# A change to a kernel

A Trainium2 kernel in raw Bass. Each change is traced through the code before it is run; then its result is given, and at the end why.

## The inputs

From the reference program:

~~~python
kernel_name = 'mk_decoder_preln_d1_seqx_r8_85ac7c'
~~~

The reference program's inputs, by name, type and shape:

~~~text
x: float32 [4, 256, 128]
ctx_1024: float32 [4, 1601, 128]
mask_Bx1xSxS2_ff0: float32 [4, 1, 256, 1601]
L0_attn_w_qkv: float32 [3072, 128]
L0_attn_w_proj: float32 [128, 1024]
L0_attn_b_proj: float32 [128]
L0_xattn_wo_w: float32 [128, 128]
L0_xattn_wo_b: float32 [128]
L0_ffn_Wgate: float32 [128, 8]
L0_ffn_bgate: float32 [8]
L0_ffn_W1: float32 [8, 128, 256]
L0_ffn_b1: float32 [8, 256]
L0_ffn_W2: float32 [8, 128, 256]
L0_ffn_b2: float32 [8, 256]
L0_ffn_Wg: float32 [8, 256, 256]
L0_ffn_bg: float32 [8, 256]
L0_ffn_Wl: float32 [8, 256, 256]
L0_ffn_bl: float32 [8, 256]
L0_ffn_W3: float32 [8, 256, 128]
L0_ffn_b3: float32 [8, 128]
~~~

## The kernel

This version passes the check below. Parts that the changes do not touch are left out, as marked.

~~~python
import concourse.bass as bass
from concourse import mybir
from contextlib import ExitStack
F32 = mybir.dt.float32
BF16 = mybir.dt.bfloat16
I16 = mybir.dt.int16
I32 = mybir.dt.int32
U32 = mybir.dt.uint32
ALU = mybir.AluOpType
ACT = mybir.ActivationFunctionType
AX = mybir.AxisListType
B, S, D = 4, 256, 128
T = B * S
NT = T // 128
S2 = 1601
KT = (S2 + 127) // 128
KFULL = S2 // 128
KTAIL = S2 - KFULL * 128
H, DH = 16, 64
HP = H // 2
# ... lines 21 to 29 left out
OUT_TILES = ((0, S // 128), (S // 128, NT - S // 128), (NT - S // 128, NT))
FFN_TILES = ((0, NT - S // 128), (NT - S // 128, NT))
NBLK = 2 * T // 128 + NE - 1
ROWS = NE * T + (NE - 1) * 128
ROW = D + 2
AHEAD = (3 * S * 2 - NE * 127 + 127) // 128
PADS = ROWS // 128
# ... lines 37 to 44 left out
CHUNK = 512
# ... lines 46 to 48 left out
UNITS = tuple(range(TAIL_AT)) + (KT - 1,) + tuple(range(TAIL_AT, KT - 1))
# ... lines 50 to 83 left out
SLOT = slot_table()
# ... lines 85 to 89 left out
class Chain:
    def __init__(self, eng, sem):
        self.eng, self.sem, self.base, self.n = eng, sem, 0, 0
    def step(self, ins):
        self.n += 1
        ins.then_inc(self.sem, 1)
        self.eng.wait_ge(self.sem, self.base + self.n)
# ... lines 97 to 99 left out
    def join(self):
        self.eng.wait_ge(self.sem, self.base + self.n)
# ... lines 102 to 106 left out
def wait(eng, semaphore, value):
    if not isinstance(value, int) or value > 0:
        eng.wait_ge(semaphore, value)
def settle(eng, tally, i):
    if not isinstance(i, int):
        eng.sem_inc(tally, 1)
# ... lines 113 to 115 left out
def repeat(eng, count, body):
    body(0)
    with eng.Fori(1, count - 1) as i:
        body(i)
    body(count - 1)
def decoder_layer(nc, x, ctx_in, mask, w_qkv, w_proj, b_proj, wo_w, wo_b, Wgate, bgate,
                  W1, b1, W2, b2, Wg, bg, Wl, bl, W3, b3, out):
    stack = ExitStack()
    with stack:
        def sb(name, shape, dt=F32):
            return stack.enter_context(nc.sbuf_tensor(name, shape, dt))
        def sem(name):
            return stack.enter_context(nc.semaphore(name))
        ident = sb("ident", [128, 128])
# ... lines 130 to 138 left out
        xnT = sb("xnT", [128, T])
# ... lines 140 to 146 left out
        woT = sb("woT", [128, D])
# ... lines 148 to 162 left out
        mask_hi = sb("mask_hi", [128, 8])
# ... lines 164 to 168 left out
        xo = sb("xo", [128, D])
# ... lines 170 to 192 left out
        VCOLS = H * VW + 32 - VW
        region_b = sb("region_b", [128, 2 * S2 + KT * D + KT * VCOLS + HP * S])
        at = 0
        def cut(region, size):
            nonlocal at
            at += size
            return region[:, at - size:at]
# ... lines 200 to 206 stand in the diff
        pickw = cut(region_b, 2 * NT * NE).rearrange("p (k t e) -> p k t e", k=2, t=NT)
        gidf = cut(region_b, NT * 8).rearrange("p (t e) -> p t e", t=NT)
        place = cut(region_b, NT * NE).rearrange("p (t e) -> p t e", t=NT)
        slotf = cut(region_b, 2 * NT).rearrange("p (k t) -> p k t", k=2)
        over = cut(region_b, NE * NE).rearrange("p (e i) -> p e i", e=NE)
        past = cut(region_b, NBLK * NE).rearrange("p (j e) -> p j e", e=NE)
        nblocks = cut(region_b, NE)
        ends = cut(region_b, NE)
        leaps = cut(region_b, NE)
        tablef = cut(region_b, 2 * NBLK).rearrange("p (k j) -> p k j", k=2)
        assert at <= 2 * S2 + KT * D + KT * VCOLS + HP * S
# ... lines 218 to 228 stand in the diff
        kf = cut(region_p, T)
        vf = cut(region_p, T).rearrange("p (t e) -> p t e", t=NT)
# ... lines 231 to 237 left out
        assert at <= 8 * S2
        at = 0
        mask_odd = cut(region_p, 2 * S2).rearrange("p (u k) -> p u k", u=2)
        pT = cut(region_p, 2 * 3 * CHUNK).rearrange("p (u c) -> p u c", u=2)
        v_odd = cut(region_p, KT * (H * VW + 32 - VW)).rearrange("p (t c) -> p t c", t=KT)
        xoT = cut(region_p, HG * S).rearrange("p (g q) -> p g q", g=HG)
# ... lines 244 to 248 left out
        at = 8 * S2 - 1024
# ... lines 250 to 255 left out
        at = 0
# ... lines 257 to 269 left out
        at = 0
        w12 = cut(region_k, NE * 2 * FF)
        w3_sb = cut(region_k, NE * 2 * D)
        assert at <= 4 * S2
        region_g = sb("region_g", [128, HP * T])
        oT = region_g[:, :].rearrange("p (h t) -> p h t", h=HP)
        at = 0
        wgl = cut(region_g, NE * 2 * 2 * FF)
        assert at == HP * T
        at = 0
        qnat_123 = cut(region_g, 6 * HP * 64).bitcast(BF16).rearrange("p (t h r) -> p t h r", t=6, h=HP)
        qstack = (qstack_01[:, 0, :, :], qstack_01[:, 1, :, :], qstack_2, qstack_3)
        pair = [stack.enter_context(nc.psum_tensor(f"pair{i}", [128, 1024], F32)) for i in range(4)]
        st_bank = (pair[2][:, 0:512], pair[2][:, 512:1024], pair[3][:, 0:512])
        any_row = pair[3][0:1, 384:512]
        out_home = (pair[2][:, 0:256], pair[2][:, 512:1024], pair[3][:, 0:256])
# ... lines 286 to 306 stand in the diff
        dispatched = [sem("dispatched_ahead"), sem("dispatched_last")]
        xblk_loaded = [sem(f"xblk_loaded_{u}") for u in range(RING_X)]
# ... lines 309 to 315 left out
        ident_made = sem("ident_made")
        iota_made = sem("iota_made")
        wproj_T = sem("wproj_T")
        wpT_made = sem("wpT_made")
# ... lines 320 to 327 stand in the diff
        xn_T = sem("xn_T")
        xnT_made = sem("xnT_made")
# ... lines 330 to 332 left out
        qkv_rounded = sem("qkv_rounded")
# ... lines 334 to 352 left out
        ones_made = sem("ones_made")
        probe_made = sem("probe_made")
# ... lines 355 to 365 left out
        v_moved = sem("v_moved")
# ... lines 367 to 401 left out
        block = stack.enter_context(nc.Block())
        x_tiles = x.rearrange("b (t p) d -> p (b t) d", p=128)
# ... lines 404 to 415 stand in the diff
            for u in range(RING_Y):
                eng.wait_ge(ydisp_written[u], 16 * len(range(u, NBLK, RING_Y)))
            for k in range(2):
                eng.dma_start(ytok[:, k, tiles, :], y_tiles[k, :, tiles, :]).then_inc(ytok_loaded[half], 16)
        def half_store(eng, half):
            tiles = slice(half * NT // 2, (half + 1) * NT // 2)
            eng.wait_ge(y_added[half], 1)
            eng.dma_start(out_tiles[:, tiles, :], acc[:, tiles, :]).then_inc(out_written, 16)
        def half_add(eng, half, signal):
            tiles = slice(half * NT // 2, (half + 1) * NT // 2)
            eng.wait_ge(ytok_loaded[half], 32)
            eng.wait_ge(acc_made, 1)
            eng.tensor_tensor(acc[:, tiles, :], acc[:, tiles, :], ytok[:, 0, tiles, :], ALU.add).then_inc(signal, 1)
            eng.wait_ge(signal, 1)
            eng.tensor_tensor(acc[:, tiles, :], acc[:, tiles, :], ytok[:, 1, tiles, :], ALU.add).then_inc(y_added[half], 1)
# ... lines 431 to 435 left out
        @block.sync
        def _(sp):
# ... lines 438 to 445 stand in the diff
            sp.dma_start(bproj_bc[:, :], b_proj.partition_broadcast(128)).then_inc(small_loaded, 16)
            sp.dma_start(wob_bc[:, :], wo_b.partition_broadcast(128)).then_inc(small_loaded, 16)
# ... lines 448 to 483 stand in the diff
                sp.wait_ge(slot_done, SLOT["maxima", s] + 1)
                for a in range(2):
                    sp.dma_start(qstack[b][64 * a + SHIFT:64 * a + SROWS, 2 * g:2 * g + 2, :].rearrange("i j q -> i (j q)"),
# ... lines 487 to 489 left out
            sp.wait_ge(mclamp_made, 2 * B)
            for j in range(NBLK):
                if j in (0, AHEAD):
                    part = j // AHEAD
                    sp.wait_ge(table_made, 1 + part)
                    sp.wait_ge(dispatched[part], 32 * (FFN_TILES[part][1] - FFN_TILES[part][0]))
                row = sp.value_load(table[0:1, 0, j:j + 1], min_val=0, max_val=ROWS - 128)
                if j >= RING_X:
                    i = j - RING_X
                    sp.wait_ge(ydisp_written[i % RING_Y], 16 * (i // RING_Y + 1))
                sp.dma_start(xblk[:, j % RING_X, :], xdisp[bass.ds(row, 128), :]).then_inc(xblk_loaded[j % RING_X], 16)
            half_load(sp, 0)
            half_store(sp, 0)
            sp.wait_ge(out_written, 32)
        @block.gpsimd
        def _(pool):
            chain = Chain(pool, pool_step)
            chain.step(pool.memset(ident[:, :], 0.0))
            pool.affine_select(out=ident[:, :], in_=ident[:, :], compare_op=ALU.not_equal, fill=1.0, base=0,
                               pattern=[[-1, 128]], channel_multiplier=1).then_inc(ident_made, 1)
            pool.iota(iota_e[:, :], pattern=[[1, NE]], base=0, channel_multiplier=0,
                      allow_small_or_imprecise_dtypes=True).then_inc(iota_made, 1)
# ... lines 512 to 546 stand in the diff
            def pads_store(first, end):
                pool.dma_start(xdisp[first * 128:end * 128, 0:D + 1].rearrange("(n p) c -> p n c", p=128),
                               pad_row.unsqueeze(1).broadcast_to([128, end - first, D + 1])).then_inc(pads_written, 16)
# ... lines 550 to 554 left out
            for home, step, base in ((home_e, T, 0), (steps_128, 128, 0), (whole_128, 128, 128), (iota_j, 1, 0), (iota_row, 128, 0)):
                pool.iota(home[:, :], pattern=[[step, home.shape[1]]], base=base, channel_multiplier=0,
                          allow_small_or_imprecise_dtypes=True).then_inc(consts_made, 1)
# ... lines 558 to 577 stand in the diff
            pool.memset(qnat_0.rearrange("p t h (a r) -> p (t h) a r", a=2)[:, :, :, KROWS:64], 0.0).then_inc(qpads_made, 1)
            def mask_clamp(b, t):
# ... lines 580 to 582 left out
            def split_maxima(s):
# ... lines 584 to 587 left out
                src, rest = (home[:, s % 2, :].rearrange("p (a r) -> p a r", a=2) for home in (nmax, nrest))
                chain.step(pool.tensor_copy(part[:, :, 0, :], src))
                chain.step(pool.tensor_tensor(rest, src, part[:, :, 0, :], ALU.subtract))
                chain.step(pool.tensor_copy(part[:, :, 1, :], rest))
                chain.step(pool.tensor_tensor(rest, rest, part[:, :, 1, :], ALU.subtract))
                pool.tensor_copy(part[:, :, 2, :], rest).then_inc(nparts_made, 1)
            pool.wait_ge(proj_mm, len(OUT_TILES))
            pool.memset(qnat_123.rearrange("p t h (a r) -> p (t h) a r", a=2)[:, :, :, KROWS:64], 0.0).then_inc(qpads_made, 1)
            pool.wait_ge(xn_made, 1 + len(OUT_TILES))
# ... lines 597 to 601 left out
            chain.step(pool.tensor_tensor(xn_later, xn_later, rows_of(0), ALU.subtract))
# ... lines 603 to 605 left out
            chain.step(pool.tensor_tensor(xn_later, xn_later, rows_of(1), ALU.subtract))
# ... lines 607 to 609 left out
            split_maxima(0)
            pool.wait_ge(x1_made, len(OUT_TILES))
# ... lines 612 to 618 stand in the diff
                pool.dma_start(wgl.rearrange("p (r f) -> p r f", r=2 * NE)[:, :, n * FF:(n + 1) * FF],
                               w.rearrange("e (k p) f -> p (e k) f", p=128)).then_inc(experts_loaded, 16)
            for k in range(2):
                pool.iota(xrow[:, :, k, D + 1].bitcast(I32), pattern=[[128, NT]], base=k * T, channel_multiplier=1).then_inc(copies_made, 1)
            def experts_load():
                last = event_of(2 * KT * HG * (B - 1) - 1)
                pool.wait_ge(st_mm, last + 1)
                pool.wait_ge(xpv_mm, KT * HG * (B - 1))
                for n, w in enumerate((W1, W2)):
# ... lines 628 to 631 left out
                for n, v in enumerate((b1, b2, bg, bl)):
                    pool.dma_start(bias_bc.rearrange("p (e f) -> p e f", e=NE)[:, :, n * FF:(n + 1) * FF],
                                   v.partition_broadcast(128)).then_inc(experts_loaded, 16)
            for s in range(1, GROUPS):
# ... lines 636 to 638 left out
                b, g = divmod(s, HG)
                if 1 <= b < B - 1 and g == 0:
                    pool.wait_ge(st_mm, event_of(2 * KT * HG * b - 1) + 1)
                    for a in range(2):
                        keys_load(b + 1, a)
# ... lines 644 to 646 left out
                if b + 1 < B and g == 2:
                    if b:
                        pool.wait_ge(v_loaded, 32 * b)
                        pool.wait_ge(xpv_mm, KT * HG * b)
# ... lines 651 to 657 stand in the diff
                pool.tensor_copy(xrow[:, tiles, 1, 0:D], xrow[:, tiles, 0, 0:D]).then_inc(copies_made, 1)
                pool.wait_ge(copies_made, 3 + part)
                pool.wait_ge(slots_made, 1 + part)
                for t in range(*FFN_TILES[part]):
                    for k in range(2):
                        pool.indirect_dma_start(xdisp, bass.IndirectOffsetOnAxis(ap=slots[:, k, t:t + 1].bitcast(U32), axis=0),
# ... lines 664 to 667 left out
            for j in range(NBLK):
                pool.wait_ge(yblk_made, j + 1)
                pool.indirect_dma_start(ydisp, bass.IndirectOffsetOnAxis(ap=xblk[:, j % RING_X, D + 1:ROW].bitcast(U32), axis=0),
# ... lines 671 to 674 left out
        def _(pe):
            pe.wait_ge(ident_made, 1)
            pe.wait_ge(wproj_loaded, 16)
            wproj_nat = x1[:, :, :].rearrange("p t d -> p (t d)")
# ... lines 679 to 709 stand in the diff
            def project_qk(hp, c):
                if c == 0:
# ... lines 712 to 730 stand in the diff
                last.then_inc(qkv_mm, 1)
            def dots(hp, b):
# ... lines 733 to 736 left out
                for h in range(2):
                    rows = slice(64 * h, 64 * h + 64)
                    for t in range(2):
                        last = pe.matmul(pair[0][:, h * 512 + t * 256:h * 512 + (t + 1) * 256],
                                         qf[rows, b * S + t * 128:b * S + (t + 1) * 128],
                                         kf[rows, b * S:(b + 1) * S], start=True, stop=True)
# ... lines 743 to 748 stand in the diff
                    for t in range(2):
                        for k in range(2):
                            c = h * 512 + k * 256 + t * 128
                            a = (2 * h + t) * 256 + k * 128
                            last = pe.transpose(pair[1][:, c:c + 128], attn[:, b % 2, a:a + 128], ident[:, :])
                last.then_inc(attn_T, 1)
            def attn_values(hp, b):
                s = B * hp + b
# ... lines 757 to 762 stand in the diff
                        last = pe.matmul(pair[3][64 * h:64 * h + 64, 512:768], vf[:, 2 * b + k, 64 * h:64 * h + 64],
                                         attnT[:, h * 512 + k * 256:h * 512 + (k + 1) * 256],
# ... lines 765 to 778 stand in the diff
                    if b == 2 and not last:
                        project_v(hp + 1)
# ... lines 781 to 796 stand in the diff
                first, end = OUT_TILES[c]
                pe.wait_ge(o_made, B * (HP - 1) + end // 2)
                for i, t in enumerate(range(first, end)):
                    for n in range(HP):
# ... lines 801 to 807 stand in the diff
                if b == 0:
                    pe.wait_ge(qnat_made[0], 5)
# ... lines 810 to 814 left out
                for t in range(2):
                    for h in range(HP):
                        c = h * S + t * 128
                        last = pe.transpose(home[:, :].bitcast(BF16)[:, c:c + 128],
# ... lines 819 to 826 left out
            def chunks(p, masked):
                n, s, c, home = SLOT["chunks", p], p // KT, UNITS[p % KT], pair[SLOT["chunks", p] % 2]
# ... lines 829 to 835 left out
                def one(a, r, at, k0, size):
# ... lines 837 to 840 left out
                    if masked:
                        last = pe.matmul(out_, ident[:, :], masks[b % 2][:, q, k0:k0 + size], start=False, stop=True,
                                         skip_group_check=True)
# ... lines 844 to 863 left out
            def tile_scores(e, masked):
# ... lines 865 to 871 left out
                for j in range(2):
                    for n in halves(e):
                        (s, t), a = divmod(n // 2, KT), n % 2
                        b, g = divmod(s, HG)
                        rows = 128 if t < KFULL else KTAIL
# ... lines 877 to 887 left out
            def tile_values(m):
                s, t = divmod(m, KT)
                b, g = divmod(s, HG)
                rows = 128 if t < KFULL else KTAIL
                if t == 0:
                    wait(pe, xoT_made, s)
                    if g == 0:
                        pe.wait_ge(v_moved, 2 * (b + 1))
# ... lines 896 to 960 left out
            def ranks(part):
                first, end = FFN_TILES[part]
# ... lines 963 to 972 left out
            def totals(part):
                bank, end = total_bank[part], FFN_TILES[part][1]
# ... lines 975 to 1002 left out
            def block_T(j):
                pe.wait_ge(xblk_loaded[j % RING_X], 16 * (j // RING_X + 1))
                wait(pe, xblkT_made, j)
                pe.transpose(xT_bank, xblk[:, j % RING_X, 0:D], ident[:, :]).then_inc(xblk_T, 1)
# ... lines 1007 to 1062 left out
                if j == NBLK:
                    weights_transposes()
# ... lines 1065 to 1088 stand in the diff
                act.activation(wT[:, :], pair[3][:, 0:384], ACT.Copy).then_inc(wT_made, 1)
            def round_qkv(hp, c):
                act.wait_ge(qkv_mm, 3 * hp + c + 1)
                wait(act, qkv_made, 3 * hp + c - 2)
                act.activation(qkv16[:, c, :], qkv_home(hp, c)[:, :], ACT.Copy, scale=FXP * NUDGE, bias=-0.5).then_inc(qkv_rounded, 1)
            def round_dots(hp, b):
# ... lines 1095 to 1097 left out
                act.activation(dot16[:, b % 2, :], pair[0][:, :], ACT.Copy,
                               scale=NUDGE * DH ** -0.5 / FXP, bias=-0.5).then_inc(dots_rounded, 1)
            def exps(hp, b):
# ... lines 1101 to 1103 left out
                for k in range(4):
                    last = act.activation(expd[:, b % 2, k * 256:(k + 1) * 256], dotf[:, b % 2, k * 256:(k + 1) * 256],
                                          ACT.Exp, scale=1.0 / FXP, accum_out=esum[:, b % 2, k:k + 1])
                last.then_inc(exp_made, 1)
            def attn_move(hp, b):
                s = B * hp + b
                act.wait_ge(attn_T, s + 1)
# ... lines 1111 to 1151 stand in the diff
            def rows_of(p):
                return qnat_0.rearrange("p t h (a r) -> p (t h) a r", a=2)[:, :, :, 8 * p:8 * p + 8]
            std_of(2, OUT_TILES[0])
            act.wait_ge(qhigh_made, 1)
            act.activation(rows_of(3), rows_of(0), ACT.Copy).then_inc(qnat_made[0], 1)
            act.activation(rows_of(5), rows_of(0), ACT.Copy).then_inc(qnat_made[0], 1)
            act.wait_ge(qmid_made, 1)
            act.activation(rows_of(4), rows_of(1), ACT.Copy).then_inc(qnat_made[0], 1)
            act.activation(rows_of(6), rows_of(1), ACT.Copy).then_inc(qnat_made[0], 1)
            queries_move(0)
            std_of(3, OUT_TILES[1])
            std_of(4, OUT_TILES[2])
# ... lines 1164 to 1166 left out
            def tile_exp(e):
                first, last = halves(e)[0], halves(e)[-1]
                rows = 128 if first // 2 % KT < KFULL or last // 2 % KT < KFULL else KTAIL
                k, size = first % 3 * CHUNK, CHUNK * (last + 1 - first)
                act.wait_ge(st_mm, e + 1)
                wait(act, xpv_mm, (last - 6) // 2 + 1)
                home = pair[2] if e % 2 == 0 else st_bank[2]
                act.activation(pT[0:rows, first // 3 % 2, k:k + size], home[0:rows, 0:size], ACT.Exp).then_inc(expt_made, 1)
            def group_move(s):
                act.wait_ge(xpv_mm, KT * (s + 1))
                if s >= HG:
                    act.wait_ge(slot_full, SLOT["finish", s // HG - 1, 0] + 1)
                act.activation(xoT[:, s % HG, :], pair[3][:, 512 + s % 2 * S:512 + (s % 2 + 1) * S], ACT.Copy).then_inc(xoT_made, 1)
# ... lines 1180 to 1199 left out
            def block_move(j):
                act.wait_ge(xblk_T, j + 1)
                wait(act, up_mm, j - 1)
                act.activation(xblkT[:, j % 2, :], xT_bank, ACT.Copy).then_inc(xblkT_made, 1)
            def zed_move(j):
                act.wait_ge(zed_T, j + 1)
                wait(act, gl_mm, j - 1)
                act.activation(zedT[:, j % 2, :], zT_bank, ACT.Copy).then_inc(zedT_made, 1)
# ... lines 1208 to 1211 left out
            def ogl_move(j):
                act.wait_ge(ogl_T, j + 1)
                wait(act, y_mm, j - 1)
                act.activation(oglT[:, j % 2, :], oT_bank, ACT.Copy).then_inc(oglT_made, 1)
# ... lines 1216 to 1234 left out
            act.activation(combT[:, :, :].rearrange("e t p -> e (t p)"), pair[0][0:NE, :], ACT.Copy).then_inc(combT_made, 1)
# ... lines 1236 to 1238 left out
        def _(dve):
            chain = Chain(dve, dve_step)
            def layer_norm(n, src, tiles=(0, NT), meanwhile=None):
# ... lines 1242 to 1258 left out
                last.then_inc(xn_made, 1)
# ... lines 1260 to 1263 left out
            dve.wait_ge(small_loaded, 16 * 7)
            chain.step(dve.tensor_scalar(bproj_fx[:, :], bproj_bc[:, :], FXP * NUDGE, -0.5, ALU.mult, ALU.add))
            def make_qkv(hp, c):
                dve.wait_ge(qkv_rounded, 3 * hp + c + 1)
# ... lines 1268 to 1271 left out
                home = (qf, kf, vf)[c]
                src = qkv16[:, c, :] if c < 2 else qkv16[:, c, :].rearrange("p (t e) -> p t e", t=NT)
                truncate(home, src).then_inc(qkv_made, 1)
# ... lines 1275 to 1279 left out
            def make_attn(hp, b):
# ... lines 1281 to 1288 left out
                dve.tensor_scalar(attn[:, b % 2, :], attn_h[:, b % 2, :], MAGIC, MAGIC, ALU.add,
                                  ALU.subtract).then_inc(attn_made, 1)
            def make_o(hp, b):
# ... lines 1292 to 1294 left out
                dve.tensor_scalar(o16[:, :], pair[3][:, 512:768], NUDGE / FXP, -0.5, ALU.mult, ALU.add).then_inc(o_rounded, 1)
                dve.wait_ge(o_rounded, s + 1)
                home = oT[:, hp, b * S:(b + 1) * S] if isinstance(hp, int) else \
                    region_g[:, bass.ds(hp * T + b * S, S)]
                truncate(home, o16[:, :]).then_inc(o_made, 1)
# ... lines 1300 to 1303 left out
            def head_pair(hp):
                chain.repetition(start, hp, steps)
                first, last = (isinstance(hp, int) and hp == end for end in (0, HP - 1))
                for b in range(B):
                    if b + 1 < B or not last:
                        make_dots(*batch_of(hp, b, 1))
                    if last and b == B - 1:
                        dve.wait_ge(probe_made, NT)
                        dve.tensor_reduce(mask_any[:, :], mask_hi[:, :], AX.X, ALU.max,
                                          apply_absolute_value=True).then_inc(any_made, 1)
                    make_attn(hp, b)
                    if b == 1 and not last:
                        make_qkv(hp + 1, 0)
                    if b or not first:
                        make_o(*batch_of(hp, b, -1))
                    if last and b == B - 1:
                        dve.wait_ge(any_T, 1)
                        dve.tensor_reduce(mask_flag[:, :], any_row, AX.X, ALU.max).then_inc(flag_made, 1)
                    if b == 1 and not last:
                        make_qkv(hp + 1, 1)
                    if b == 0 and not first:
                        make_qkv(hp, 2)
            repeat(dve, HP, head_pair)
            chain.after(start, HP, steps)
            def attention_out(c):
# ... lines 1329 to 1347 left out
                dve.wait_ge(xn_made, 2)
# ... lines 1349 to 1390 left out
            def finish_tiles(b, piece, home):
                n = SLOT["finish", b, piece]
                if piece == 0:
# ... lines 1394 to 1396 left out
                    dve.tensor_tensor(cnat.rearrange("p t (h c) -> p t h c", h=H), heads[:, :, :, 0:XD],
                                      rsum_x[:, :, :].unsqueeze(3).broadcast_to([128, 2, H, XD]), ALU.mult).then_inc(slot_done, 1)
                elif piece == 1:
                    dve.wait_ge(slot_full, n + 1)
                    dve.tensor_copy(cT, home[:, 0:S]).then_inc(slot_done, 1)
# ... lines 1402 to 1409 left out
            def route(part):
                first, end = FFN_TILES[part]
# ... lines 1412 to 1419 left out
                dve.tensor_tensor(gw[:, tiles, 0], gtop[:, tiles, 1], gtop[:, tiles, 0], ALU.subtract).then_inc(gdiff_made, 1)
# ... lines 1421 to 1451 left out
            def block_table(first, end, leap):
                count = end - first
                every = [128, count, NE]
                rows, experts = tablef[:, 0, first:end], tablef[:, 1, first:end]
# ... lines 1456 to 1465 left out
                dve.tensor_copy(table[:, :, first:end], tablef[:, :, first:end]).then_inc(table_made, 1)
# ... lines 1467 to 1514 left out
            def zed_of(j):
# ... lines 1516 to 1521 left out
                dve.tensor_tensor(zed[:, j % 2, :], upb[:, 0:FF], upb[:, FF:2 * FF], ALU.mult).then_inc(z_made, 1)
# ... lines 1523 to 1526 left out
            def ogl_of(j):
                dve.wait_ge(silu_made, j + 1)
                wait(dve, ogl_T, j - 1)
                dve.tensor_tensor(ogl[:, j % 2, :], silu[:, j % 2, :], glb[:, j % 2, FF:2 * FF], ALU.mult).then_inc(ogl_made, 1)
# ... lines 1531 to 1560 left out
~~~

## The check

Each version is built for the chip and then run in the instruction-level simulator with its race detector on. The run must end, and the outputs must be finite and agree with the reference within bounds. A version can fail by a data race, a semaphore race, a deadlock, NaN or inf, wrong values, a read of memory that it has not written, or a refusal by the build. The simulator fills memory that was never written with NaN and refuses most reads of bytes that still belong to an earlier tile.

## Change 1, to the kernel above

~~~diff
--- before.py
+++ after.py
@@ -200,7 +200,13 @@
         mask_sb = cut(region_b, 2 * S2).rearrange("p (t k) -> p t k", t=2)
         v_next = cut(region_b, KT * D).rearrange("p (t d) -> p t d", t=KT)
         v_aug = cut(region_b, KT * VCOLS).rearrange("p (t c) -> p t c", t=KT)
-        qstack_01 = cut(region_b, HP * S).bitcast(BF16).rearrange("p (b h q) -> p b h q", b=2, h=HP)
+        q_words = cut(region_b, HP * S)
+        qstack_01 = q_words.bitcast(BF16).rearrange("p (b h q) -> p b h q", b=2, h=HP)
+        at = 0
+        raw_0 = cut(q_words, KT * D).rearrange("p (t d) -> p t d", t=KT)
+        tail_2, tail_3 = cut(q_words, D), cut(q_words, D)
+        negb = cut(q_words, 64).bitcast(BF16)
+        assert at <= HP * S
         at = 0
         bias_bc = cut(region_b, NE * 4 * FF)
         slot_at = cut(region_b, 2 * NT * NE).rearrange("p (k t e) -> p k t e", k=2, t=NT)
@@ -218,11 +224,12 @@
         wpT_words = sb("wpT", [128, HP * D])
         wpT = wpT_words[:, :].rearrange("p (h d) -> p h d", h=HP)
         qstack_3 = wpT_words[:, 0:HP * S // 2].bitcast(BF16).rearrange("p (h q) -> p h q", h=HP)
-        v_nat = region_b[:, 0:KT * D].rearrange("p (t d) -> p t d", t=KT)
         region_k = sb("region_k", [128, 8 * S2])
         kstack = region_k[:, :].bitcast(BF16).rearrange("p (u h k) -> p u h k", u=2, h=HP)
-        ctxT = region_k[:, 0:4 * S2].rearrange("p (u k) -> p u k", u=4)
         kparts = region_k[:, 4 * S2:7 * S2].bitcast(BF16).rearrange("p (u i k) -> p u i k", u=2, i=3)
+        raw_2 = region_k[:, 7 * S2:7 * S2 + KFULL * D].rearrange("p (t d) -> p t d", t=KFULL)
+        raw_3 = region_b[:, 0:KFULL * D].rearrange("p (t d) -> p t d", t=KFULL)
+        assert KFULL * D <= S2
         region_p = sb("region_p", [128, 8 * S2])
         at = 0
         qf = cut(region_p, T)
@@ -286,21 +293,21 @@
         def maxima_in(home):
             return home[:, :].bitcast(BF16)[0:24, 2 * MAXIMA_AT:2 * MAXIMA_AT + 128]
         def qkv_home(hp, c):
-            return pair[(2, 0, 1)[c]] if isinstance(hp, int) and hp == 0 else pair[2]
+            return pair[(2, 0, 2)[c]] if hp == 0 else pair[2]
         kimg = nc.dram_tensor("kimg", (B, 128, HP, S2), BF16, kind="Internal").ap()
         xdisp = nc.dram_tensor("xdisp", (ROWS, ROW), F32, kind="Internal").ap()
         ydisp = nc.dram_tensor("ydisp", (2 * T + ROWS, D), F32, kind="Internal").ap()
         x_loaded = sem("x_loaded")
         small_loaded = sem("small_loaded")
         wproj_loaded = sem("wproj_loaded")
-        ctx_loaded = [sem("ctx_loaded_even"), sem("ctx_loaded_odd")]
+        ctx_loaded = [sem(f"ctx_loaded_{k}") for k in range(B)]
         wnat_loaded = sem("wnat_loaded")
         mask_loaded = [sem("mask_loaded_0"), sem("mask_loaded_1")]
         keys_loaded = [sem("keys_loaded_even"), sem("keys_loaded_odd")]
         ones_loaded = sem("ones_loaded")
         shift_loaded = sem("shift_loaded")
         probe_loaded = [sem("probe_loaded_0"), sem("probe_loaded_1")]
-        kimg_written = [sem("kimg_written_even"), sem("kimg_written_odd")]
+        kimg_written = sem("kimg_written")
         v_loaded = sem("v_loaded")
         experts_loaded = sem("experts_loaded")
         pads_written = sem("pads_written")
@@ -320,8 +327,8 @@
         small_T = sem("small_T")
         smallT_made = sem("smallT_made")
         ctx_T = sem("ctx_T")
-        ctxT_made = sem("ctxT_made")
-        kparts_made = sem("kparts_made")
+        cast_made = sem("cast_made")
+        ctx_sub = sem("ctx_sub")
         var_made = sem("var_made")
         std_made = sem("std_made")
         xn_made = sem("xn_made")
@@ -404,12 +411,15 @@
         out_tiles = out.rearrange("b (t p) d -> p (b t) d", p=128)
         w_rows = w_qkv.rearrange("(c e) d -> e c d", c=3)
         mask_tiles = mask.rearrange("b a (t p) k -> (b a) t p k", p=128)
-        CTX_ORDER = (2, 3, 0, 1)
-        ctx_home = (v_nat, v_next, v_nat, v_next)
+        CTX_ORDER = (0, 2, 3, 1)
+        ctx_home = ((raw_0, raw_0[:, KFULL, :]), (raw_2, tail_2), (raw_3, tail_3), (v_next, v_next[:, KFULL, :]))
         def ctx_load(eng, b, home, signal):
-            eng.dma_start(home[:, 0:KFULL, :],
+            whole, tail = home
+            eng.dma_start(whole[:, 0:KFULL, :],
                           ctx_in[b, 0:KFULL * 128, :].rearrange("(t p) d -> p t d", p=128)).then_inc(signal, 16)
-            eng.dma_start(home[0:KTAIL, KFULL, :], ctx_in[b, KFULL * 128:S2, :]).then_inc(signal, 16)
+            eng.dma_start(tail[0:KTAIL, :], ctx_in[b, KFULL * 128:S2, :]).then_inc(signal, 16)
+        def half_of(h):
+            return h // 2, h % 2 * 1024, (1024, S2 - 1024)[h % 2], pair[1 if h < 2 else 2]
         y_tiles = ydisp[0:2 * T, :].rearrange("(k t p) d -> k p t d", k=2, p=128)
         def half_load(eng, half):
             tiles = slice(half * NT // 2, (half + 1) * NT // 2)
@@ -438,8 +448,7 @@
             sp.dma_start(x_in[:, :, :], x_tiles).then_inc(x_loaded, 16)
             sp.dma_start(wnat[:, :, :], w_rows[0:128, :, :]).then_inc(wnat_loaded, 16)
             sp.dma_start(x1[:, :, :].rearrange("p t d -> p (t d)"), w_proj).then_inc(wproj_loaded, 16)
-            for k in range(2):
-                ctx_load(sp, CTX_ORDER[k], ctx_home[k], ctx_loaded[k % 2])
+            ctx_load(sp, CTX_ORDER[0], ctx_home[0], ctx_loaded[0])
             for a in range(2):
                 sp.dma_start(xo[:, :].rearrange("o (g a e) -> o a g e", g=HG, a=2)[:, a, :, :],
                              wo_w.rearrange("o (a g e) -> o a g e", a=2, g=HG)[:, a, :, :]).then_inc(small_loaded, 16)
@@ -448,36 +457,30 @@
             sp.dma_start(bgate_bc[:, :], bgate.partition_broadcast(128)).then_inc(small_loaded, 16)
             sp.dma_start(wgate[:, :], Wgate).then_inc(small_loaded, 16)
             sp.dma_start(b3_sb[:, :], b3).then_inc(small_loaded, 16)
+            for k in range(1, B):
+                ctx_load(sp, CTX_ORDER[k], ctx_home[k], ctx_loaded[k])
             def weights_load(hp):
                 sp.wait_ge(w_T, hp)
                 sp.dma_start(wnat[:, :, :], w_rows[bass.ds(hp * 128, 128), :, :]).then_inc(wnat_loaded, 16)
             def image_store(k):
-                sp.wait_ge(kparts_made, k + 1)
+                sp.wait_ge(cast_made, 6 * (k + 1))
                 for p, (i, j) in enumerate(PRODUCTS):
                     for a in range(2):
                         sp.dma_start(kimg[CTX_ORDER[k], 64 * a + 8 * p:64 * a + 8 * p + 8, :, :].rearrange("d h k -> h d k"),
-                                     kparts[64 * a:64 * a + 64, k % 2, j, :]).then_inc(kimg_written[k % 2], 16)
-            for k in range(2, 4):
-                sp.wait_ge(ctx_T, 2 * (k - 1))
-                ctx_load(sp, CTX_ORDER[k], ctx_home[k], ctx_loaded[k % 2])
-                if k == 2:
-                    weights_load(1)
-                    image_store(0)
-            weights_load(2)
-            image_store(1)
-            weights_load(3)
-            image_store(2)
-            image_store(3)
-            for hp in range(4, HP):
-                weights_load(hp)
+                                     kparts[64 * a:64 * a + 64, k % 2, j, :]).then_inc(kimg_written, 16)
             def ones_load(u):
                 for a in range(2):
                     sp.dma_start(kstack[64 * a + SHIFT:64 * a + SROWS, u, :, :],
                                  ones.unsqueeze(1).broadcast_to([SROWS - SHIFT, HP, S2])).then_inc(ones_loaded, 16)
-            for k in range(2):
-                sp.wait_ge(kimg_written[k], 448)
+            weights_load(1)
+            image_store(0)
             sp.wait_ge(ones_made, 1)
             ones_load(0)
+            for k in range(1, B):
+                weights_load(2 * k)
+                weights_load(2 * k + 1)
+                image_store(k)
+            sp.wait_ge(kimg_written, 224 * B)
             ones_load(1)
             def shift_load(s):
                 b, g = divmod(s, HG)
@@ -512,35 +515,24 @@
             pool.wait_ge(ident_made, 1)
             pool.tensor_copy(identb[:, :], ident[:, :]).then_inc(ident_made, 1)
             pool.wait_ge(ident_made, 2)
+            pool.tensor_scalar(negb, ident[:, :], -1.0, None, ALU.mult).then_inc(ident_made, 1)
             pool.memset(ones, 1.0).then_inc(ones_made, 1)
             chain.step(pool.memset(v_aug[:, :, :], 1.0))
-            def split(parts, rest, src, signal):
-                for i in range(3):
-                    if i < 2:
-                        chain.step(pool.tensor_copy(parts[:, i, :], src))
-                        chain.step(pool.tensor_tensor(rest, src, parts[:, i, :], ALU.subtract))
-                        src = rest
-                    else:
-                        pool.tensor_copy(parts[:, i, :], src).then_inc(signal, 1)
             def move_values(nat, home, signal):
                 for rows, tiles in ((128, slice(0, KFULL)), (KTAIL, slice(KFULL, KT))):
                     dst = home[0:rows, tiles, 0:H * VW].rearrange("p t (h c) -> p t h c", h=H)
                     src = nat[0:rows, tiles, :].rearrange("p t (h c) -> p t h c", h=H)
                     pool.tensor_copy(dst[:, :, :, 0:XD], src).then_inc(signal, 1)
-            for k, b in enumerate(CTX_ORDER):
-                pool.wait_ge(ctxT_made, 2 * k + 2)
-                if k >= 2:
-                    pool.wait_ge(kimg_written[k % 2], 224)
-                split(kparts[:, k % 2, :, :], ctxT[:, k, :], ctxT[:, k, :], kparts_made)
-            move_values(v_nat, v_aug, v_moved)
+            pool.wait_ge(ctx_loaded[0], 32)
+            pool.wait_ge(xn_made, 1)
+            move_values(raw_0, v_aug, v_moved)
             pool.wait_ge(v_moved, 2)
             def keys_load(b, a):
                 pool.dma_start(kstack[64 * a:64 * a + KROWS, b % 2, :, :],
                                kimg[b, 64 * a:64 * a + KROWS, :, :]).then_inc(keys_loaded[b % 2], 16)
             def probe_load(u, slot):
                 pool.dma_start(mask_sb[:, slot, :], mask_tiles[u // 2, u % 2]).then_inc(probe_loaded[slot], 16)
-            probe_load(0, 0)
-            probe_load(NT - 1, 1)
+            probe_load(0, 1)
             pool.memset(pad_row, 0.0).then_inc(pads_made, 1)
             pool.iota(pad_index, pattern=[[128, PADS]], base=2 * T, channel_multiplier=1).then_inc(pads_made, 1)
             pool.wait_ge(pads_made, 2)
@@ -558,20 +550,25 @@
             chain.step(pool.memset(upto[:, :, :], 1.0))
             pool.affine_select(out=upto[:, :, :], in_=upto[:, :, :], compare_op=ALU.is_ge, fill=0.0, base=0,
                                pattern=[[1, NE], [-1, NE]], channel_multiplier=0).then_inc(consts_made, 1)
-            for k in range(2):
-                pool.wait_ge(kimg_written[k], 448)
             for u in range(1, NT - 1):
                 pool.wait_ge(probe_made, u)
-                probe_load(u, 0)
-                if u <= 2 * 2:
-                    keys_load(*divmod(u - 1, 2))
-                else:
-                    pads_store(0, PADS // 2) if u == 5 else pads_store(PADS // 2, PADS)
+                probe_load(u, 1)
+                if u in (1, 2):
+                    pads_store(0, PADS // 2) if u == 1 else pads_store(PADS // 2, PADS)
+                if u in (3, 4):
+                    pool.wait_ge(kimg_written, 224)
+                    keys_load(0, u - 3)
+                if u == NT - 3:
+                    pool.wait_ge(ctx_T, 2 * 3)
+                    probe_load(NT - 1, 0)
             def mask_load(b):
                 for t in range(2):
                     pool.dma_start(masks[b % 2][:, t, :], mask_tiles[b, t]).then_inc(mask_loaded[t], 16)
             pool.wait_ge(probe_made, NT)
             mask_load(0)
+            pool.wait_ge(kimg_written, 224 * B)
+            for a in range(2):
+                keys_load(1, a)
             pool.dma_start(xdisp[:, D + 1:ROW].rearrange("(n p) c -> p (n c)", p=128), pad_index.bitcast(F32),
                            allow_slow_non_contiguous=True).then_inc(pads_written, 16)
             pool.wait_ge(ones_loaded, 64)
@@ -612,7 +609,7 @@
             mask_load(1)
             pool.memset(v_odd, 1.0).then_inc(v_odd_set, 1)
             pool.wait_ge(v_odd_set, 1)
-            pool.wait_ge(ctx_loaded[1], 64)
+            pool.wait_ge(ctx_loaded[B - 1], 32)
             pool.wait_ge(qstack_made, B)
             pool.wait_ge(pads_written, 48)
             for n, w in enumerate((Wg, Wl)):
@@ -651,7 +648,7 @@
                     move_values(v_next, v_heads[(b + 1) % 2], v_moved)
                     if b + 2 < B:
                         pool.wait_ge(v_moved, 2 * (b + 2))
-                        ctx_load(pool, b + 2, v_next, v_loaded)
+                        ctx_load(pool, b + 2, ctx_home[B - 1], v_loaded)
             def dispatch(part):
                 tiles = slice(*FFN_TILES[part])
                 pool.wait_ge(xn_made, 5 + part)
@@ -679,31 +676,40 @@
             for n in range(HP):
                 last = pe.transpose(pair[3][:, n * 128:(n + 1) * 128], wproj_nat[:, n * 128:(n + 1) * 128], ident[:, :])
             last.then_inc(wproj_T, 1)
-            def ctx_transposes(k, pairs):
-                pe.wait_ge(ctx_loaded[k % 2], 32 * (k // 2 + 1))
-                for half, tiles in enumerate((range(0, 8), range(8, KT))):
-                    if k:
-                        pe.wait_ge(ctxT_made, 2 * k + half)
-                        pe.wait_ge(qkv_rounded, 3 + min(k + 1, 3))
-                    for t in tiles:
-                        rows = 128 if t < KFULL else KTAIL
-                        c = (t % 8) * 128
-                        last = pe.transpose(pair[pairs[half]][:, c:c + rows], ctx_home[k][0:rows, t, :], ident[0:rows, 0:rows])
-                    last.then_inc(ctx_T, 1)
+            def ctx_transposes(h):
+                k, _, _, home = half_of(h)
+                pe.wait_ge(ctx_loaded[k], 32)
+                if h == 1:
+                    pe.wait_ge(cast_made, 3)
+                elif h:
+                    pe.wait_ge(qkv_rounded, 3 * (h - 1) + 3)
+                for t in (range(0, 8), range(8, KT))[h % 2]:
+                    rows = 128 if t < KFULL else KTAIL
+                    c = (t % 8) * 128
+                    tile = ctx_home[k][0][:, t, :] if t < KFULL else ctx_home[k][1][0:KTAIL, :]
+                    last = pe.transpose(home[:, c:c + rows], tile, ident[0:rows, 0:rows])
+                last.then_inc(ctx_T, 1)
+            def ctx_subtract(h, i):
+                k, first, size, home = half_of(h)
+                if h == 0:
+                    pe.wait_ge(ident_made, 3)
+                pe.wait_ge(cast_made, 3 * h + i + 1)
+                for c in range(0, size, 512):
+                    end = min(c + 512, size)
+                    last = pe.matmul(home[:, c:end], negb, kparts[:, k % 2, i, first + c:first + end],
+                                     start=False, stop=True, skip_group_check=True)
+                last.then_inc(ctx_sub, 1)
             def xn_transposes(n, home, tiles):
                 pe.wait_ge(xn_made, n)
                 for i, t in enumerate(range(*tiles)):
                     last = pe.transpose(home[:, i * 128:(i + 1) * 128], xn[:, t, :] if n == 1 else xrow[:, t, 0, 0:D], ident[:, :])
                 last.then_inc(xn_T, 1)
-            ctx_transposes(0, (0, 1))
+            ctx_transposes(0)
             xn_transposes(1, pair[2], (0, NT))
-            pe.wait_ge(wpT_made, 1)
-            pe.wait_ge(small_loaded, 16 * 7)
-            pe.transpose(pair[3][:, 0:128], xo[:, :], ident[:, :]).then_inc(small_T, 1)
             def weights_T(hp):
                 pe.wait_ge(wnat_loaded, 16 * (hp + 1))
-                if isinstance(hp, int) and hp == 0:
-                    pe.wait_ge(smallT_made, 1)
+                if hp == 0:
+                    pe.wait_ge(wpT_made, 1)
                 for c in range(3):
                     last = pe.transpose(pair[3][:, c * 128:(c + 1) * 128], wnat[:, c, :], ident[:, :])
                 last.then_inc(w_T, 1)
@@ -712,19 +718,16 @@
                     pe.wait_ge(wT_made, hp + 1)
                     pe.wait_ge(xnT_made, 1)
                 wait(pe, qkv_rounded, 3 * hp)
-                if c and not (isinstance(hp, int) and hp == 0):
+                if c and hp:
                     pe.wait_ge(qkv_rounded, 3 * hp + 1)
-                if not isinstance(hp, int):
-                    pe.wait_ge(ctxT_made, 2 * B)
+                if c == 0 and hp >= 2:
+                    pe.wait_ge(cast_made, 3 * (hp + 1))
                 for n in range(2):
                     last = pe.matmul(qkv_home(hp, c)[:, n * 512:(n + 1) * 512], wT[:, c * 128:(c + 1) * 128],
                                      xnT[:, n * 512:(n + 1) * 512], start=True, stop=True)
                 last.then_inc(qkv_mm, 1)
             def project_v(hp):
-                if not (isinstance(hp, int) and hp == 0):
-                    pe.wait_ge(qkv_rounded, 3 * hp + 2)
-                if isinstance(hp, int) and hp == 1:
-                    pe.wait_ge(ctxT_made, 4)
+                pe.wait_ge(qkv_rounded, 3 * hp + 2 if hp else 1)
                 for t in range(NT):
                     last = pe.matmul(qkv_home(hp, 2)[:, t * 128:(t + 1) * 128], xnT[:, t * 128:(t + 1) * 128],
                                      wT[:, 256:384], start=True, stop=True)
@@ -743,6 +746,8 @@
                 last.then_inc(dots_mm, 1)
             def attn_transposes(hp, b):
                 s = B * hp + b
+                if s == 0:
+                    pe.wait_ge(cast_made, 6)
                 pe.wait_ge(attn_made, s + 1)
                 wait(pe, attnT_made, s)
                 for h in range(2):
@@ -757,6 +762,8 @@
                 if b == 0:
                     pe.wait_ge(qkv_made, 3 * hp + 3)
                 pe.wait_ge(attnT_made, s + 1)
+                if s == 0:
+                    pe.wait_ge(smallT_made, 1)
                 wait(pe, o_rounded, s)
                 for k in range(2):
                     for h in range(2):
@@ -765,14 +772,21 @@
                                          start=(k == 0), stop=(k == 1))
                 last.then_inc(pv_mm, 1)
             weights_T(0)
+            ctx_subtract(0, 0)
             project_qk(0, 0)
-            pe.wait_ge(ctxT_made, 2)
+            ctx_subtract(0, 1)
             project_qk(0, 1)
+            pe.wait_ge(small_loaded, 16 * 7)
+            pe.transpose(pair[3][:, 512:640], xo[:, :], ident[:, :]).then_inc(small_T, 1)
+            ctx_transposes(1)
             project_v(0)
+            ctx_subtract(1, 0)
             dots(0, 0)
+            ctx_subtract(1, 1)
             dots(0, 1)
             def head_pair(hp):
-                first, last = (isinstance(hp, int) and hp == end for end in (0, HP - 1))
+                first, last = hp == 0, hp == HP - 1
+                half = hp + 2 if hp + 2 < 2 * B else None
                 for b in range(B):
                     if b == 0 and not last:
                         weights_T(hp + 1)
@@ -781,16 +795,20 @@
                         attn_values(hp, 1)
                     if b + 2 < B or not last:
                         dots(*batch_of(hp, b, 2))
+                    if half is not None and b == 2:
+                        ctx_transposes(half)
+                    if half is not None and b == 3:
+                        ctx_subtract(half, 0)
                     if b < 2 and not last:
                         project_qk(hp + 1, b)
                     if (b or not first) and (b != 2 or last):
                         attn_values(*batch_of(hp, b, -1))
+                    if half is not None and b == 3:
+                        ctx_subtract(half, 1)
                     if last and b == B - 1:
                         pe.wait_ge(any_made, 1)
                         pe.transpose(any_row, mask_any[:, :], ident[:, :]).then_inc(any_T, 1)
                     attn_transposes(hp, b)
-                    if first and b:
-                        ctx_transposes(b, (2, 2))
                     if last and b == 2:
                         project_out(0)
             def project_out(c):
@@ -801,7 +819,8 @@
                         last = pe.matmul(out_home[c][:, i * 128:(i + 1) * 128], oT[:, n, t * 128:(t + 1) * 128],
                                          wpT[:, n, :], start=(n == 0), stop=(n == HP - 1))
                 last.then_inc(proj_mm, 1)
-            repeat(pe, HP, head_pair)
+            for hp in range(HP):
+                head_pair(hp)
             attn_values(HP - 1, B - 1)
             project_out(1)
             def queries_T(b, home):
@@ -1065,24 +1084,21 @@
             down_bias()
         @block.scalar
         def _(act):
-            act.wait_ge(wproj_T, 1)
-            act.activation(wpT[:, :, :].rearrange("p h d -> p (h d)"), pair[3][:, :], ACT.Copy).then_inc(wpT_made, 1)
-            def ctx_move(k, pairs):
-                for half, size in enumerate((1024, S2 - 1024)):
-                    act.wait_ge(ctx_T, 2 * k + half + 1)
-                    act.activation(ctxT[:, k, half * 1024:half * 1024 + size], pair[pairs[half]][:, 0:size],
-                                   ACT.Copy).then_inc(ctxT_made, 1)
+            def ctx_cast(h, i):
+                k, first, size, home = half_of(h)
+                if i == 0:
+                    act.wait_ge(ctx_T, h + 1)
+                    if k >= 2 and h % 2 == 0:
+                        act.wait_ge(kimg_written, 224 * (k - 1))
+                else:
+                    act.wait_ge(ctx_sub, 2 * h + i)
+                act.activation(kparts[:, k % 2, i, first:first + size], home[:, 0:size], ACT.Copy).then_inc(cast_made, 1)
             def std_of(n, tiles=(0, NT)):
                 act.wait_ge(var_made, n)
                 act.activation(std[:, slice(*tiles)], var_eps[:, slice(*tiles)], ACT.Sqrt).then_inc(std_made, 1)
             def xn_move(n, home, src):
                 act.wait_ge(xn_T, n)
                 act.activation(home, src, ACT.Copy).then_inc(xnT_made, 1)
-            std_of(1)
-            ctx_move(0, (0, 1))
-            xn_move(1, xnT[:, :], pair[2][:, :])
-            act.wait_ge(small_T, 1)
-            act.activation(woT[:, :], pair[3][:, 0:128], ACT.Copy).then_inc(smallT_made, 1)
             def weights_move(hp):
                 act.wait_ge(w_T, hp + 1)
                 wait(act, qkv_mm, 3 * hp)
@@ -1111,41 +1127,60 @@
                 wait(act, pv_mm, s)
                 act.activation(attnT, pair[1][:, :], ACT.Copy).then_inc(attnT_made, 1)
             def mask_probe(u, slot):
-                act.wait_ge(probe_loaded[slot], 16 * (u + 1) if slot == 0 else 16)
-                column = mask_hi[:, u:u + 1] if isinstance(u, int) else mask_hi[:, bass.ds(u, 1)]
-                act.activation(mask_sb[:, slot, :], mask_sb[:, slot, :], ACT.Abs, accum_out=column).then_inc(probe_made, 1)
+                act.wait_ge(probe_loaded[slot], 16 * (u + 1) if slot else 16)
+                act.activation(mask_sb[:, slot, :], mask_sb[:, slot, :], ACT.Abs,
+                               accum_out=mask_hi[:, u:u + 1]).then_inc(probe_made, 1)
+            std_of(1)
+            act.wait_ge(wproj_T, 1)
+            act.activation(wpT[:, :, :].rearrange("p h d -> p (h d)"), pair[3][:, :], ACT.Copy).then_inc(wpT_made, 1)
+            ctx_cast(0, 0)
+            xn_move(1, xnT[:, :], pair[2][:, :])
             weights_move(0)
-            for c in range(3):
-                round_qkv(0, c)
+            ctx_cast(0, 1)
+            round_qkv(0, 0)
+            ctx_cast(0, 2)
+            round_qkv(0, 1)
+            ctx_cast(1, 0)
+            round_qkv(0, 2)
+            ctx_cast(1, 1)
             round_dots(0, 0)
+            ctx_cast(1, 2)
             round_dots(0, 1)
+            act.wait_ge(small_T, 1)
+            act.activation(woT[:, :], pair[3][:, 512:640], ACT.Copy).then_inc(smallT_made, 1)
             def head_pair(hp):
-                first, last = (isinstance(hp, int) and hp == end for end in (0, HP - 1))
+                first, last = hp == 0, hp == HP - 1
+                half = hp + 2 if hp + 2 < 2 * B else None
                 for b in range(B):
                     if b == 0 and not last:
                         weights_move(hp + 1)
                     exps(hp, b)
                     if b or not first:
                         attn_move(*batch_of(hp, b, -1))
+                    if half is not None and b == 3:
+                        ctx_cast(half, 1)
                     if b == 2 and not last:
                         round_qkv(hp + 1, 2)
                     if b + 2 < B or not last:
                         round_dots(*batch_of(hp, b, 2))
                     if b < 2 and not last:
                         round_qkv(hp + 1, b)
-                    if first and b:
-                        ctx_move(b, (2, 2))
+                    if half is not None and b >= 2:
+                        ctx_cast(half, 0 if b == 2 else 2)
                     if last and b == 0:
-                        mask_probe(HP - 1, 1)
+                        mask_probe(HP - 1, 0)
                     if last and b == 2:
-                        mask_probe(HP - 2, 0)
+                        mask_probe(HP - 2, 1)
                 if not first and not last:
-                    mask_probe(hp - 1, 0)
-            repeat(act, HP, head_pair)
+                    mask_probe(hp - 1, 1)
+            for hp in range(HP):
+                head_pair(hp)
             attn_move(HP - 1, B - 1)
             def queries_move(b):
                 if b == 2:
                     act.wait_ge(ones_loaded, 64)
+                if b == 0:
+                    act.wait_ge(v_moved, 2)
                 act.wait_ge(q_T, b + 1)
                 home = pair[2 + (b + 1) % 2 if b else 0]
                 act.activation(qstack[b], home[:, :].bitcast(BF16).rearrange("p (h q) -> p h q", h=HP), ACT.Copy).then_inc(qstack_made, 1)
~~~

### Trace

1. The diff, hunk by hunk.
- q_words (2048 words of region_b) gets aliases raw_0, tail_2, tail_3, negb.
- v_nat and ctxT go. raw_2 is in region_k, raw_3 in region_b.
- qkv_home(0,2) becomes pair[2]. ctx_loaded becomes four semaphores and kimg_written becomes one. kparts_made and ctxT_made give way to cast_made and ctx_sub.
- CTX_ORDER is (0,2,3,1), with new homes and `half_of`.
- SP loads all contexts early and stores images on the single kimg_written.
- Pool drops `split`, makes negb, and changes the probe and key loads. Its ctx_loaded wait ahead of the expert loads is renumbered, and its v_next load takes ctx_home[B - 1].
- PE gets ctx_transposes(h) and ctx_subtract(h, i), moves small_T to pair[3] columns 512:640, and unrolls head_pair.
- ACT gets ctx_cast, the probes swap slots, and queries_move(0) waits v_moved.

2. Sizes. With KT=13 and D=128, raw_0 has 1664 words, the tails 256 and negb 64. The sum is 1984 ≤ 2048. raw_3 has 1536 words and mask_sb slot 0 has 1601, so slot 1 is untouched. raw_2 ends at 7*S2+1536, below 8*S2. The regions themselves do not grow. negb is 128 bf16 columns and kparts is bf16, so the matmul operands match in dtype and lie in SBUF.

3. Does negb exist before use? Pool writes it with the third ident_made increment, and ctx_subtract(0, 0) has `pe.wait_ge(ident_made, 3)`. Its last reader is h=7, at hp=5. queries_move(0) and queries_move(1) overwrite q_words much later and wait q_T. raw_0 is also read by move_values, and `act.wait_ge(v_moved, 2)` closes that reader.

4. Does a probe load overwrite raw_3? Among the probe loads, slot 0 is written only by probe_load(NT-1, 0), after `pool.wait_ge(ctx_T, 2 * 3)`. The raw_3 halves are h=4 and h=5, so six ctx_T increments cover both. Slot 1 takes probes 0 to 6, each behind probe_made u. mask_probe(6,1) waits 16*7=112, which is seven loads. mask_probe(7,0) waits 16. The counts agree.

5. PE and ACT prologue, looking for a cycle. ACT does cast(0,0), xn_move, weights_move(0), then cast(0,1) on ctx_sub 1. PE does transposes(0), xn, weights_T(0), subtract(0,0) on cast 1, project_qk(0,0), then subtract(0,1) on cast 2. ACT goes on with round(0,0), cast(0,2) on ctx_sub 2 and round(0,1). PE transposes(1) waits cast 3. project_v(0) waits qkv_rounded 1, which frees pair[2]. subtract(1,0) waits cast 4 and subtract(1,1) waits cast 5; each cast precedes the ACT step that needs later PE work. No cycle appears in the printed order.

6. Steady trips. At hp=0, half=2: at b=2 PE issues project_v(1), then transposes(2) on qkv_rounded 6. ACT rounds (1,2) before cast(2,0). At b=3 subtract(2,0) waits cast 7, and cast(2,1) comes before subtract(2,1). At hp=1, project_qk(2,0) waits cast 9, which is three halves of three. At the end project_qk(7,0) waits 24, and eight halves give 24. pair[2] is handed over correctly. In attention pair[1] is protected by `pe.wait_ge(cast_made, 6)`. pair[3] columns 512:640 are protected by smallT_made before the first attn_values.

7. kparts reuse. Context k=2 writes slot 0, whose DMA readers are image 0's 14 DMAs (7 products, 2 halves), worth 224. ACT waits `act.wait_ge(kimg_written, 224 * (k - 1))`, so 224 at h=4, at hp=2 and b=2. Which increments can make 224? SP runs image_store(0), ones_load(0), weights_load(2), weights_load(3), then image_store(1) after cast_made 12. cast_made 12 is reached at the end of hp=1, and weights_load(3) needs only w_T 3. Nothing in that list waits for kimg_written. Image 1's DMAs also increment kimg_written and can be in flight before ACT's wait.

8. Does one issuing queue order those completions? The Trainium skill's DMA page says that completion is not FIFO per issuing engine, and that two DMAs in flight on one semaphore let a later one's increments fill an earlier one's count. So 224 can be made partly from image 1 while a store of image 0 still reads kparts slot 0. The old code had kimg_written[k % 2], where image 2 could not start before the wait on image 0. No line closes the merged form.

9. The same pattern recurs. At h=6 the wait for 448 can be met with image 2's increments, as image_store(2) starts at cast_made 18. Pool's `pool.wait_ge(kimg_written, 224)` before keys_load(0, …) comes at u=3, when image 1 has been issued; kimg[0] could be read early. The waits for 224 * B are totals and are sound.

10. Other shared counters. ctx_loaded is separate per k, so 32 is exact there. v_loaded stays serialised by v_moved. wnat_loaded stays serialised by w_T. keys_load(1, …) and ones_load(1) use kstack half 1, over kparts and raw_2, after all images are written.

11. Arithmetic of ctx_subtract. Four 128-column transposes fill each 512-column bank, then `start=False` matmuls span the bank. The Trainium skill's PSUM page says that a matmul with first_mm clears the written-bits of the whole bank in the quadrants it writes. If each fp32 transpose carries that flag, only the last 128 columns keep their bits. Columns 0:384 are then overwritten with -h instead of accumulating. The next part becomes -h, the second subtraction gives 0, and the three parts sum to zero for most keys. The flag that `pe.transpose` sets is not printed, so this is a strong suspicion of wrong values, which would be seen only when outputs are compared.

12. Weighing. The merged kimg_written is a shared counter whose partial waits can be met by another image's increments, on printed lines alone, and a detector meets it in mid run at hp=2. The written-bits question would surface at the end. A semaphore race is therefore the expected first failure, with wrong values as the runner-up.

Verdict before the run: it fails with a semaphore race (chance of passing: 20 in 100).

### Result

The version failed with a semaphore race.

~~~text
SemaphoreRace: Activation (I-11408) waits for semaphore $116 kimg_written >= 224, which can be met by SP (I-73) (incremented it to 16), SP (I-74) (incremented it to 32), SP (I-75) (incremented it to 48), SP (I-76) (incremented it to 64), SP (I-77) (incremented it to 80), SP (I-78) (incremented it to 96), SP (I-79) (incremented it to 112), SP (I-80) (incremented it to 128), SP (I-81) (incremented it to 144), SP (I-82) (incremented it to 160), SP (I-83) (incremented it to 176), SP (I-84) (incremented it to 192), SP (I-85) (incremented it to 208), SP (I-86) (incremented it to 224) and also by SP (I-95) (incremented it to 240), SP (I-96) (incremented it to 256), SP (I-97) (incremented it to 272), SP (I-98) (incremented it to 288), SP (I-99) (incremented it to 304), SP (I-100) (incremented it to 320), SP (I-101) (incremented it to 336), SP (I-102) (incremented it to 352), SP (I-103) (incremen
~~~

## Trying a fix

Steps 7 to 9 found it. The message, cut at its end, has ACT's kimg_written >= 224 met by image 0's fourteen stores (I-73 to I-86) and also by image 1's (I-95 onward). The counts need a semaphore per parity, at ACT's two partial waits and Pool's one.

~~~diff
--- before.py
+++ after.py
@@ -308,5 +308,5 @@
         shift_loaded = sem("shift_loaded")
         probe_loaded = [sem("probe_loaded_0"), sem("probe_loaded_1")]
-        kimg_written = sem("kimg_written")
+        kimg_written = [sem("kimg_written_even"), sem("kimg_written_odd")]
         v_loaded = sem("v_loaded")
         experts_loaded = sem("experts_loaded")
@@ -468,5 +468,5 @@
                     for a in range(2):
                         sp.dma_start(kimg[CTX_ORDER[k], 64 * a + 8 * p:64 * a + 8 * p + 8, :, :].rearrange("d h k -> h d k"),
-                                     kparts[64 * a:64 * a + 64, k % 2, j, :]).then_inc(kimg_written, 16)
+                                     kparts[64 * a:64 * a + 64, k % 2, j, :]).then_inc(kimg_written[k % 2], 16)
             def ones_load(u):
                 for a in range(2):
@@ -481,5 +481,6 @@
                 weights_load(2 * k + 1)
                 image_store(k)
-            sp.wait_ge(kimg_written, 224 * B)
+            for k in range(2):
+                sp.wait_ge(kimg_written[k], 224 * B // 2)
             ones_load(1)
             def shift_load(s):
@@ -557,5 +558,5 @@
                     pads_store(0, PADS // 2) if u == 1 else pads_store(PADS // 2, PADS)
                 if u in (3, 4):
-                    pool.wait_ge(kimg_written, 224)
+                    pool.wait_ge(kimg_written[0], 224)
                     keys_load(0, u - 3)
                 if u == NT - 3:
@@ -567,5 +568,6 @@
             pool.wait_ge(probe_made, NT)
             mask_load(0)
-            pool.wait_ge(kimg_written, 224 * B)
+            for k in range(2):
+                pool.wait_ge(kimg_written[k], 224 * B // 2)
             for a in range(2):
                 keys_load(1, a)
@@ -1090,5 +1092,5 @@
                     act.wait_ge(ctx_T, h + 1)
                     if k >= 2 and h % 2 == 0:
-                        act.wait_ge(kimg_written, 224 * (k - 1))
+                        act.wait_ge(kimg_written[k % 2], 224)
                 else:
                     act.wait_ge(ctx_sub, 2 * h + i)
~~~

Image 2 raises the even semaphore only after cast_made 18, behind ACT's wait for image 0, so its increments follow the counted ones for Pool as well. Image 3 stands likewise to image 1. Each total is 448. One semaphore is added. The larger risk is step 11: if each transpose clears its bank's written-bits, ctx_subtract overwrites most columns and wrong values appear next. Chance of passing: 58 in 100.

The patched version gave wrong values.

~~~text
output 0 (4, 256, 128): relative error 2.422e-01 (under 2e-2 is asked for); farthest at (1, 94, 118): -0.30741941928863525 for -2.8607306480407715
~~~

### A second try, on top of the first

The first cure holds: the semaphore race is gone, and the wrong values that it hid now show. The message names output 0 only; the recount makes step 11's suspicion the likely cause. ctx_transposes fills a 512-column bank with four pe.transpose calls, and each likely clears the bank's written-bits, as the Trainium skill's PSUM page describes for first_mm. Only columns 384:512 stay set. In the others ctx_subtract(h, 0) leaves -p0 instead of x - p0, so part 1 is -p0; ctx_subtract(h, 1) adds p0, part 2 is 0, and the parts sum to 0. Half 1's 65-column tail has its own bank and survives. One repair is to clear once per bank and set every column. Matmuls against ident with an explicit start, placed where the bank is filled, do that and keep the subtraction on PE.

~~~diff
--- before.py
+++ after.py
@@ -690,5 +690,6 @@
                     c = (t % 8) * 128
                     tile = ctx_home[k][0][:, t, :] if t < KFULL else ctx_home[k][1][0:KTAIL, :]
-                    last = pe.transpose(home[:, c:c + rows], tile, ident[0:rows, 0:rows])
+                    last = pe.matmul(home[:, c:c + rows], tile, ident[0:rows, 0:rows],
+                                     start=(c % 512 == 0), stop=True, skip_group_check=True)
                 last.then_inc(ctx_T, 1)
             def ctx_subtract(h, i):
~~~

tile.T @ ident gives the same transposed block. The matmul at column 0 or 512 clears its bank; the later three find clear bits, overwrite and set them, so all columns can accumulate -p0 and then -p1. Counts, waits and space stay as they are. Risks: the fp32 product may round differently, or the wrong values may have a source in a left-out line. The arithmetic fits well enough to favour a pass. Chance of passing: 80 in 100.

The patched version passed the check.

The pass confirms both cures to the checker (the patched version was not run on a chip). Only the matmul line differs between the last two runs, so it removed the wrong values; which columns were wrong no run printed, and the flag that `pe.transpose` sets was a guess. The patch cures the fault. It gives up the transpose calls in `ctx_transposes` and one semaphore, but no overlap. No run tested Pool's changed waits alone.

## Why change 1 failed

A wait below the total of a semaphore that only DMAs raise is sound only if each increment that it does not count is ordered after the wait or after the increments that it counts. That is the rule in the first message. Before the change, the pair `kimg_written[k % 2]` and Pool's wait on 224 before `split` for k >= 2 kept it.

The second fault has a rule of its own. By the Trainium skill's PSUM page, a write with first_mm clears the written-bits of its whole bank in the quadrants it writes, and a matmul without it adds only where the bit is set. Blocks in the same quadrants of one bank that are accumulated onto only after all of them are written must therefore have no clear after the first block's. The last run agrees with this. Before the change nothing accumulated onto these transposes: ACT copied them to ctxT and Pool subtracted there.

A chip can be harmed (not run): the Trainium skill's DMA page says that DMAs in flight on one semaphore let a later one fill an earlier one's count. ACT could then overwrite kparts while image 0 is still being read, or Pool could load keys too early.

The trace in hindsight. Steps 7 and 8 decided the first failure. Step 9 extended it rightly to h=6 and to Pool's wait before `keys_load(0, u - 3)`.

Step 11 was a suspicion, since the flag set by `pe.transpose` is not printed. The runs bear it out: with the race cured the outputs were wrong, and replacing that one call made them right. Step 12 ranked the two in the order in which they showed.

The patched version keeps the order traced in steps 5 and 6, the overlays of steps 2 to 4 and the counters of step 10, so those doubts close for the checker.

To carry over. When several semaphores are merged into one, check for each wait below the total whether a later batch of DMAs is ordered after that wait, or after all the increments that the wait counts; if it is ordered after neither, its increments can stand in for the earlier batch. When accumulation follows several writes into the same quadrants of one PSUM bank, check also that only the first of them clears the written-bits.
